# A change to a kernel

A Trainium2 kernel in raw Bass. Each change is traced through the code before it is run; then its result is given, and at the end why.

## The inputs

From the reference program:

~~~python
kernel_name = 'mk_xattn_ffn_d2_seqx_r4_91e8bc'
~~~

The reference program's inputs, by name, type and shape:

~~~text
x: float32 [4, 512, 512]
ctx_1024: float32 [4, 512, 256]
L0_xattn_in_proj_w: float32 [512, 256]
L0_xattn_conv_w: float32 [512, 1, 4]
L0_xattn_conv_b: float32 [512]
L0_xattn_x_proj_w: float32 [48, 512]
L0_xattn_dt_proj_w: float32 [512, 16]
L0_xattn_dt_proj_b: float32 [512]
L0_xattn_A_log: float32 [512, 16]
L0_xattn_D: float32 [512]
L0_ffn_Wr: float32 [512, 32]
L0_ffn_Wg: float32 [32, 512, 352]
L0_ffn_Wu: float32 [32, 512, 352]
L0_ffn_Wd: float32 [32, 352, 512]
L0_ffn_Wsg: float32 [512, 1408]
L0_ffn_Wsu: float32 [512, 1408]
L0_ffn_Wsd: float32 [1408, 512]
L0_ffn_Wse: float32 [512, 1]
L1_xattn_Wq: float32 [512, 512]
L1_xattn_bq: float32 [512]
L1_xattn_Wk: float32 [256, 512]
L1_xattn_bk: float32 [512]
L1_xattn_Wv: float32 [256, 512]
L1_xattn_bv: float32 [512]
L1_xattn_Wkv_dca: float32 [256, 1024]
L1_xattn_bkv_dca: float32 [1024]
L1_xattn_qn_w: float32 [32]
L1_xattn_qn_b: float32 [32]
L1_xattn_kn_w: float32 [32]
L1_xattn_kn_b: float32 [32]
L1_xattn_kn_dca_w: float32 [32]
L1_xattn_kn_dca_b: float32 [32]
L1_xattn_Wo: float32 [512, 512]
L1_xattn_bo: float32 [512]
L1_ffn_router_w: float32 [512, 32]
L1_ffn_router_bias: float32 [32]
L1_ffn_w_gate: float32 [32, 512, 256]
L1_ffn_w_up: float32 [32, 512, 256]
L1_ffn_w_down: float32 [32, 256, 512]
L1_ffn_sw_gate: float32 [512, 512]
L1_ffn_sw_up: float32 [512, 512]
L1_ffn_sw_down: float32 [512, 512]
~~~

## The kernel

This version passes the check below. Parts that the changes do not touch are left out, as marked.

~~~python
from contextlib import ExitStack
import numpy as np
import concourse.bass as bass
from concourse import mybir
F32 = mybir.dt.float32
BF16 = mybir.dt.bfloat16
I32 = mybir.dt.int32
ALU = mybir.AluOpType
ACT = mybir.ActivationFunctionType
AX_X = mybir.AxisListType.X
P = 128
B, S, H = 4, 512, 512
T = B * S
NT = T // P
# ... lines 15 to 51 left out
class Pools:
# ... lines 53 to 61 left out
    def sem0(self, name):
        self.from0.append(self.sem(name))
        return self.from0[-1]
# ... lines 65 to 110 left out
def mamba_stage(nc, pl0, c, I, D, x):
    with ExitStack() as ctx:
        pl = Pools(nc, ctx)
# ... lines 114 to 151 left out
        sem = {n: pl.sem0("m_" + n) for n in (
# ... lines 153 to 521 left out
                                              c["ident"][:, :], start=False, stop=t == TB - 1, skip_group_check=True)
                            else:
                                i = pe.transpose(ps_w[:, lt % 2, t * P:(t + 1) * P], gate[:, t, lt * P:(lt + 1) * P],
                                                 c["ident"][:, :])
                        i.then_inc(sem["tr"], 1)
                def softplus(b, ts):
                    for t in ts:
                        pe.wait_ge(sem["relu"], TB * (b + 1))
                        pe.wait_ge(sem["corr"], TB * b + t + 1)
                        pe.wait_ge(sem["ln"], TB * b + t + 1)
                        if t >= 2:
                            pe.wait_ge(sem["dt"], TB * b + t - 1)
                        pe.matmul(ps_w[:, t % 2, :], c["ident"][:, :], dt[:, b % 2, t, :], start=True, stop=False)
                        pe.matmul(ps_w[:, t % 2, :], minus[:, :], e1[:, t, :], start=False, stop=False)
                        pe.matmul(ps_w[:, t % 2, :], c["ident"][:, :], w1[:, t, :], start=False, stop=True)\
                          .then_inc(sem["dtsum"], 1)
                def total(it):
                    for h in range(2):
                        pe.wait_ge(sem["hc"], 2 * it + h + 1)
                        for t in range(h * HB, (h + 1) * HB):
                            i = pe.matmul(ps_y[:, t, :], c["ident"][:, :], hc[:, it % 2, t, :], start=False,
                                          stop=False, skip_group_check=True)
                        i.then_inc(sem["sum"], 1)
                pe.wait_ge(sem["win"], 16)
                project(0, range(TB))
                pe.wait_ge(sem["weights"], 16 * 7)
                pe.wait_ge(sem["diag"], 2 + TB * CONV + TB)
                pe.wait_ge(sem["pad"], 2)
                convolve(0, range(HB))
                rows(0)
                steps(0, range(TB))
                through(0)
                for it in range(N_IT):
                    b, n = it // NST, it % NST
                    if b > 0:
                        if n == 0:
                            turned(b - 1, (0, 1))
                            through(b)
                        if n == 1:
                            turned(b - 1, (2, 3))
                    if b < B - 1:
                        if n == 3:
                            project(b + 1, (0, 1))
                        if n == 4:
                            project(b + 1, (2, 3))
                        if n == 5:
                            convolve(b + 1, (0, 1))
                        if n == 6:
                            convolve(b + 1, (2, 3))
                        if n == 8:
                            rows(b + 1)
                        if n == 9:
                            steps(b + 1, (0, 1))
                        if n == 10:
                            steps(b + 1, (2, 3))
                        if n == 12:
                            softplus(b + 1, range(TB))
                    total(it)
                turned(B - 1, (0, 1))
                turned(B - 1, (2, 3))
def select(dve, pause, step, ts, vals, m8, k, W, seg, gt, eq, cnt, cum):
    flat = "p t e -> p (t e)"
    at = slice(ts[0], ts[-1] + 1)
    gt, eq, cum, seg, cnt = gt[:, at, :], eq[:, at, :], cum[:, at, :], seg[:, at, :], cnt[:, at]
    pause()
    for j in ts:
        step(dve.max(m8[:, j, :], vals[:, j, :]), wait=j == ts[-1])
    vals = vals[:, at, :]
    kth = bc(m8[:, at, k - 1], 2, W)
    step(dve.tensor_tensor(gt, vals, kth, ALU.is_gt), wait=False)
    step(dve.tensor_tensor(eq, vals, kth, ALU.is_equal))
    step(dve.tensor_reduce(cnt, gt, AX_X, ALU.add), wait=False)
    step(dve.tensor_tensor_scan(cum.rearrange(flat), seg.rearrange(flat), eq.rearrange(flat), 0.0, ALU.mult, ALU.add))
    step(dve.tensor_tensor(cum, cum, bc(cnt, 2, W), ALU.add))
    step(dve.scalar_tensor_tensor(out=eq.rearrange(flat), in0=cum.rearrange(flat), scalar=float(k),
                                  in1=eq.rearrange(flat), op0=ALU.is_le, op1=ALU.mult))
    step(dve.tensor_tensor(gt, gt, eq, ALU.add))
def route_stage(nc, c, I, D, x, L, route, ahead=None, out=None):
    K, FS = (K0, FS0) if L == 0 else (K1, FS1)
    FC = FS // P
# ... lines 602 to 607 stand in the diff
    with ExitStack() as ctx:
        pl = Pools(nc, ctx)
        ctx.callback(pl.clear)
        sb = lambda n, shape, dt=F32: pl.sb(R + n, shape, dt)
        wr = sb("wr", [P, KH, NR]) if L == 0 else route["wr"]
        wg = sb("wg", [P, KH, FS]) if L == 1 else route["wg"]
        wu = sb("wu", [P, KH, FS]) if L == 1 else route["wu"]
        wd = sb("wd", [P, FC, H])
        if L == 0:
            xn, xnT = route["xn"], route["xnT"]
        else:
            xn = sb("xn", [P, NT, XW])
            xnT = sb("xnT", [P, B, KH, S])
        h = sb("h", [P, FC, S])
        sg = sb("sg", [P, 2, S])
        if L == 0:
            st = sb("st", [P, TB, 6])
            mv = sb("mv", [P, 2, TB, 2])
            ve = sb("ve", [P, 2, TB])
            rs = sb("rs", [P, 2, TB])
            late = h[:, FC - 3:FC, :].rearrange("p f s -> p (f s)")
            lgs = late[:, 0:NT * NR].rearrange("p (t e) -> p t e", e=NR)
            eq = late[:, NT * NR:NT * (NR + E)].rearrange("p (t e) -> p t e", e=E)
            m8 = late[:, NT * (NR + E):NT * (NR + E + 8)].rearrange("p (t e) -> p t e", e=8)
            mx, cnt = (late[:, NT * (NR + E + i):NT * (NR + E + i + 1)] for i in (8, 9))
        else:
            eq = h[:, 2, :].rearrange("p (t e) -> p t e", e=E)
            m8 = sb("m8", [P, NT, 8])
            mx = sb("mx", [P, NT])
            cnt = sb("cnt", [P, NT])
            base = sb("base", [P, E])
        sc = sb("sc", [P, NT, E])
        sel = sb("sel", [P, NT, E])
        hit = sb("hit", [P, TB, K, E])
        cum = hit[:, :, :, :].rearrange("p t k e -> p (t k) e")[:, 0:NT, :]
        pos = sb("pos", [P, NT, E])
        k8 = sb("k8", [P, TB, 8])
        selb = sb("selb", [P, NT, E], BF16)
        earlier = sb("earlier", [P, NT, E], BF16)
        allb = sb("allb", [P, E], BF16)
        gate = sb("gate", [P, NT])
        tk = sb("tk", [P, TB, K])
        token_i = sb("token_i", [P, NT], I32)
        seg = sb("seg", [P, NT, E])
        seg_t = sb("seg_t", [P, E, NT], BF16)
        few = seg[:, 0:2 * TB, :].rearrange("p (a t) e -> p a t e", a=2)
        if L == 1:
            bias = route["bias"]
            seg8 = sb("seg8", [P, NT, GR])
            sb_ = pos
            pr = h[:, 1, :].rearrange("p (i g) -> p i g", i=4)
            gs = sb("gs", [P, NT, GR])
            gm = sb("gm", [P, NT, GR])
            geq = sb("geq", [P, NT, GR])
            gcum = sb("gcum", [P, NT, GR])
            ones_e = sb("ones_e", [P, E])
            past = sb("past", [P, E])
            ti = sb("ti", [P, E], I32)
            tf = sb("tf", [P, E])
            tcum = sb("tcum", [P, E])
            te = sb("te", [P, 2])
            tei = sb("tei", [P, 2], I32)
        ps_t = pl.ps(R + "ps_t", [P, 2, S])
        ps_r = pl.ps(R + "ps_r", [P, 512])
        ps_p = pl.ps(R + "ps_p", [P, 512])
        ps_g = pl.ps(R + "ps_g", [P, 2, S])
        ps_u = pl.ps(R + "ps_u", [P, 2, S])
        ps_l = (ps_r, ps_p)
        lgT = [v[:, :, :].rearrange("p t e -> p (t e)") for v in (pos, sel)] if L == 0 else [sg[:, i, :] for i in range(2)]
        sem = {n: pl.sem(R + n) for n in (
            "win", "winfirst", "wdin", "wrin", "stats", "ve", "rs", "xn", "tr", "xnT", "logits", "lgT", "back", "lg", "centred", "score", "gate",
            "chain", "sel", "pos", "idx", "idx0", "g", "u", "sg", "h", "down", "xadd", "eid", "eidout", "iota", "ones", "seg", "xout", "ahead")}
        sem["scat"] = pl.sem0(R + "scat")
        tiled = "(k p) n -> p k n"
        FIRST = 3 if L == 0 else 0
        parts = ((0, FIRST * P), (FIRST * P, FS)) if L == 0 else ((0, FS),)
        win = (sem["winfirst"], sem["win"]) if L == 0 else (sem["win"],)
        pl.start_at_one()
        with nc.Block() as block:
            @block.sync
            def _(sp):
                if L == 0:
                    sp.dma_start(wr[:, :, :], I["wr0"].rearrange(tiled, p=P)).then_inc(sem["wrin"], 16)
                for which, (f0, f1) in enumerate(parts):
                    for w, name in ((wg, "wsg"), (wu, "wsu")):
                        sp.dma_start(w[:, :, f0:f1], I[f"{name}{L}"][:, f0:f1].rearrange(tiled, p=P)).then_inc(win[which], 16)
                sp.dma_start(wd[:, :, :], I[f"wsd{L}"].rearrange(tiled, p=P)).then_inc(sem["wdin"], 16)
                if L == 0:
                    A, W, loads = route["A"], route["W"], [0]
                    def load(dst, src):
                        sp.dma_start(dst, src).then_inc(sem["ahead"], 16)
                        loads[0] += 1
                    for b in range(B):
                        sp.wait_ge(sem["xadd"], 1 + TB * (b + 1))
                        sp.dma_start(D["x0"][b * S:(b + 1) * S, :].rearrange("(t p) h -> p t h", p=P),
                                     x[:, b * TB:(b + 1) * TB, :]).then_inc(sem["xout"], 16)
                        if b == 0:
                            sp.wait_ge(sem["scat"], 16 * NT * K)
                            tile_weights(I, W[0], 0, load)
                            sp.wait_ge(sem["u"], 1 + FC)
                            load(A["wk"], I["wkv"][:, 0:H].rearrange(tiled, p=P))
                            load(A["bk"], I["bkv"][:, 0:H].to_broadcast([P, H]))
                            load(A["bq"], I["bq"].to_broadcast([P, H]))
                            sp.wait_ge(sem["xout"], 1 + 16)
                            load(A["wkd"], I["wkvd"][:, 0:H].rearrange(tiled, p=P))
                            load(A["wvd"], I["wkvd"][:, H:].rearrange(tiled, p=P))
                        if b == 1:
                            sp.wait_ge(sem["u"], 1 + 2 * FC)
                            load(A["wq"], I["wq"].rearrange(tiled, p=P))
                            sp.wait_ge(sem["xout"], 1 + 32)
                            load(A["bkd"], I["bkvd"][:, 0:H].to_broadcast([P, H]))
                            for k in range(KC):
                                load(A["ctxd1"][:, k, :, :], I["ctxT"][k * P:(k + 1) * P, :]
                                     .rearrange("p (b s) -> p b s", b=B)[:, :, S2:])
                        if b == 2:
                            sp.wait_ge(sem["u"], 1 + B * FC)
                            load(A["row0"], D["xs0"][0:P, :])
                            tile_weights(I, W[1], 1, load)
                            for t in range(1, ROWS0):
                                load(route["xs"][:, t, :], D["xs0"][t * P:(t + 1) * P, :])
                            sp.wait_ge(sem["xout"], 1 + 48)
                            load(A["ctxT"], I["ctxT"][:, 0:S].rearrange(tiled, p=P))
                    sp.wait_ge(sem["xout"], 1 + 16 * B)
                    sp.wait_ge(sem["ahead"], 1 + 16 * loads[0])
                else:
                    sp.dma_start(out[T:T + P, :].rearrange("p (a z) -> p a z", z=P), bc(c["zeros"][:, :], 1, H // P))\
                      .then_inc(sem["xout"], 16)
                    sp.wait_ge(sem["eid"], 1 + 1)
                    sp.dma_start(D["expert"].rearrange("(p a) o -> p (a o)", a=2), tei[:, :]).then_inc(sem["eidout"], 16)
                    for e in range(AHEAD):
                        expert_weights(sp, I, ahead, e, e, sem["ahead"])
                    for b in range(B):
                        sp.wait_ge(sem["xadd"], 1 + TB * (b + 1))
                        sp.dma_start(out[b * S:(b + 1) * S, :].rearrange("(t p) h -> p t h", p=P),
                                     x[:, b * TB:(b + 1) * TB, :]).then_inc(sem["xout"], 16)
                    sp.wait_ge(sem["eidout"], 1 + 16)
                    sp.wait_ge(sem["ahead"], 1 + 48 * AHEAD)
                    sp.wait_ge(sem["xout"], 1 + 16 * (B + 1))
            @block.gpsimd
            def _(pool):
                pool.memset(seg[:, :, :], 1.0).then_inc(sem["ones"], 1)
                pool.memset(seg_t[:, :, :], 1.0).then_inc(sem["ones"], 1)
                if L == 1:
                    pool.memset(seg8[:, :, :], 1.0).then_inc(sem["ones"], 1)
                pool.wait_ge(sem["ones"], 1 + 2 + L)
                pool.memset(seg[:, :, 0], 0.0).then_inc(sem["seg"], 1)
                pool.memset(seg_t[:, :, 0], 0.0).then_inc(sem["seg"], 1)
                if L == 1:
                    pool.memset(seg8[:, :, 0], 0.0).then_inc(sem["seg"], 1)
                each = 1 if L == 0 else 2
                pool.iota(token_i[:, :], [[each * P, NT]], base=1, channel_multiplier=each).then_inc(sem["iota"], 1)
                for b in range(B if L == 0 else 0):
                    pool.wait_ge(sem["ve"], 1 + b + 1)
                    pool.tensor_tensor(rs[:, b % 2, :], ve[:, b % 2, :], c["minus_half"][:, 0:TB], ALU.pow).then_inc(sem["rs"], 1)
                for t in range(NT):
                    if L == 1 and t < TB:
                        pool.wait_ge(sem["idx0"], 1 + t + 1)
# ... lines 765 to 770 stand in the diff
                pool.wait_ge(sem["scat"], 16 * NT * K)
            @block.scalar
            def _(act):
                def turned(b):
                    for t in range(b * TB, (b + 1) * TB):
                        act.wait_ge(sem["tr"], 1 + t + 1)
                        act.activation(xnT[:, b, :, (t % TB) * P:(t % TB + 1) * P],
                                       ps_t[:, t % 2, :].rearrange("p (k s) -> p k s", s=P), ACT.Copy).then_inc(sem["xnT"], 1)
                def row_logits(b):
                    act.wait_ge(sem["logits"], 1 + b + 1)
                    if b >= 2:
                        act.wait_ge(sem["back"], 1 + b - 1)
                    top = NR if L == 0 else P
                    act.activation(lgT[b % 2][0:top, :], ps_l[b % 2][0:top, :], ACT.Copy).then_inc(sem["lgT"], 1)
                def scores(b):
                    act.wait_ge(sem["back"], 1 + b + 1)
                    back = ps_l[b % 2][:, 0:TB * NR].rearrange("p (t e) -> p t e", e=NR)
                    if L == 0:
                        act.activation(lgs[:, b * TB:(b + 1) * TB, :], back, ACT.Copy).then_inc(sem["lg"], 1)
                    else:
                        act.activation(sc[:, b * TB:(b + 1) * TB, :], back, ACT.Sigmoid).then_inc(sem["lg"], 1)
                def gated(b, f):
                    n = FC * b + f
                    act.wait_ge(sem["g"], 1 + n + 1)
                    if f >= 2:
                        act.wait_ge(sem["h"], 1 + n - 1)
                    else:
                        act.wait_ge(sem["h"], 1 + FC * b)
                    act.activation(sg[:, f % 2, :], ps_g[:, f % 2, :], ACT.Silu).then_inc(sem["sg"], 1)
                for b in range(B):
                    turned(b)
                    if L == 1 and b > 0:
                        scores(b - 1)
                    row_logits(b)
                    if L == 0 and b > 0:
                        scores(b - 1)
                    if b < FIRST:
                        gated(0, b)
                scores(B - 1)
                if L == 0:
                    act.wait_ge(sem["lg"], 1 + B)
                    act.activation(gate[:, :], lgs[:, :, E], ACT.Sigmoid).then_inc(sem["gate"], 1)
                    act.wait_ge(sem["centred"], 1 + 1)
                    act.activation(sc[:, :, :], sc[:, :, :], ACT.Exp).then_inc(sem["score"], 1)
                for b in range(B):
                    for f in range(FIRST if b == 0 else 0, FC):
                        gated(b, f)
            @block.vector
            def _(dve):
                done = [0]
                def step(ins, wait=True):
                    ins.then_inc(sem["chain"], 1)
                    done[0] += 1
                    if wait:
                        dve.wait_ge(sem["chain"], 1 + done[0])
                    return ins
                def pause():
                    dve.sem_inc(c["held"], 1)
                def statistics(b):
                    for j in range(TB):
                        if b > 0:
                            dve.wait_ge(sem["stats"], 1 + 2 * TB * b)
                        dve.bn_stats(st[:, j, :], x[:, b * TB + j, :]).then_inc(sem["stats"], 1)
                    dve.wait_ge(sem["stats"], 1 + 2 * TB * b + TB)
                    for j in range(TB):
                        if b >= 2:
                            dve.wait_ge(sem["xn"], 1 + TB * (b - 1))
                        dve.bn_aggr(mv[:, b % 2, j, :], st[:, j, :]).then_inc(sem["stats"], 1)
                    dve.wait_ge(sem["stats"], 1 + 2 * TB * (b + 1))
                    if b >= 2:
                        dve.wait_ge(sem["rs"], 1 + b - 1)
                    dve.tensor_scalar(ve[:, b % 2, :], mv[:, b % 2, :, 1], LN_EPS, None, ALU.add).then_inc(sem["ve"], 1)
                def normalised(b):
                    if L == 0:
                        dve.wait_ge(sem["rs"], 1 + b + 1)
                    for j in range(TB):
                        t = b * TB + j
                        mean, scale = (mv[:, b % 2, j, 0:1], rs[:, b % 2, j:j + 1]) if L == 0 else \
                            (route["ln"][:, t, 0:1], route["ln"][:, t, 2:3])
                        dve.tensor_scalar(xn[:, t, 0:H], x[:, t, :], mean, scale,
                                          ALU.subtract, ALU.mult).then_inc(sem["xn"], 1)
                def product(b, f):
                    n = FC * b + f
                    dve.wait_ge(sem["sg"], 1 + n + 1)
# ... lines 855 to 859 left out
                def slots_of(b, base1, between=None):
# ... lines 861 to 887 left out
                    step(dve.tensor_scalar(scat[:, bt, 0:K], tk[:, :, :], -1.0, None, ALU.add), wait=False)
                    dve.tensor_copy(xn[:, bt, H + K:H + 2 * K], ks).then_inc(sem["idx"], 1)
                def first_slots(base1):
                    for t in range(TB):
# ... lines 892 to 901 left out
                        step(dve.tensor_scalar(scat[:, t, 0:K], tk[:, t, :], -1.0, None, ALU.add), wait=False)
# ... lines 903 to 1033 left out
            def _(pe):
                if L == 0:
                    pe.wait_ge(sem["wrin"], 1 + 16)
                def turn(b):
# ... lines 1038 to 1090 left out
                for b in range(B):
                    turn(b)
# ... lines 1093 to 1150 left out
def expert_stage0(nc, c, I, D, x, A, first, xs):
# ... lines 1152 to 1163 left out
    with ExitStack() as ctx:
        pl = Pools(nc, ctx)
# ... lines 1166 to 1178 left out
        which = pl.sb("e0_which", [P, 1])
# ... lines 1180 to 1199 left out
        sem = {n: pl.sem0("e0_" + n) for n in (
# ... lines 1201 to 1554 left out
def expert_stage1(nc, c, I, D, x, ends, W, out):
    with ExitStack() as ctx:
        pl = Pools(nc, ctx)
# ... lines 1558 to 1585 left out
        sem = {n: pl.sem("e1_" + n) for n in ("ids", "w0", "w1", "w2", "w3", "ready", "tr", "xsT", "gu", "sg", "h",
                                              "htr", "hT", "down", "yo", "added", "preset", "iota", "named", "chosen", "first", "dest")}
        landed = [sem[f"w{s}"] for s in range(RING)]
        rows_in = [pl.sem0(f"e1_rows{q}") for q in range(RING)]
        half_out = [pl.sem0(f"e1_out{a}") for a in range(2)]
# ... lines 1591 to 1597 left out
        with nc.Block() as block:
            @block.sync
            def _(sp):
                sp.dma_start(ids[0:1, :], D["expert"][0:NTILE1, :].rearrange("n o -> o n")).then_inc(sem["ids"], 16)
                def announce(s, turn):
                    hold(sp, landed[s], 1 + 48 * (turn + (1 if s >= AHEAD else 0)), c["held"])
# ... lines 1604 to 1785 left out
def attention_stage(nc, c, I, D, x, A, ln1, wr1, bias1):
# ... lines 1787 to 1829 left out
    with ExitStack() as ctx:
        pl = Pools(nc, ctx)
# ... lines 1832 to 1866 left out
        sem = {n: pl.sem0("a_" + n) for n in (
# ... lines 1868 to 1871 left out
        xin = [pl.sem0(f"a_xin{b}") for b in range(B)]
        tile_in = [pl.sem0(f"a_tilein{j}") for j in range(TB)]
        xsum = [pl.sem0(f"a_xsum{b}") for b in range(B)]
# ... lines 1875 to 2690 left out
def program(nc, I, out, upto=9):
    with ExitStack() as ctx:
        pl = Pools(nc, ctx)
# ... lines 2694 to 2706 left out
        with ExitStack() as held:
# ... lines 2708 to 2710 left out
            with ExitStack() as early:
# ... lines 2712 to 2716 left out
                route0 = {"scat": scat0, "xnT": xnT0, "A": A, "W": first, "xs": xs0,
# ... lines 2718 to 2726 left out
        if upto >= 5:
            route1 = {"ln": ln1, "wr": wr1, "bias": bias1, "scat": pl.sb("scat1", [P, NT, K1], I32), "ends": pl.sb("ends", [1, 1 + E], I32)}
# ... lines 2729 to 2769 left out
    I = {k: nc.dram_tensor("in_" + k, v.shape, mybir.dt.from_np(v.dtype), kind="ExternalInput").ap()
         for k, v in host.items()}
# ... lines 2772 to 2775 left out
~~~

## The check

Each version is built for the chip and then run in the instruction-level simulator with its race detector on. The run must end, and the outputs must be finite and agree with the reference within bounds. A version can fail by a data race, a semaphore race, a deadlock, NaN or inf, wrong values, a read of memory that it has not written, or a refusal by the build. The simulator fills memory that was never written with NaN and refuses most reads of bytes that still belong to an earlier tile.

## Change 1, to the kernel above

~~~diff
--- before.py
+++ after.py
@@ -602,6 +602,7 @@
     NR = E + 1 if L == 0 else E
     R = f"r{L}_"
     slots = D["xs0"] if L == 0 else D["xs1"]
+    FLYING = 2
     nslot = NSLOT0 if L == 0 else NSLOT1
     scat = route["scat"]
     XU = H + 2 * K + 1
@@ -765,6 +766,9 @@
                     else:
                         pool.wait_ge(sem["idx"], 1 + t // TB + 1 - L)
                     for k in range(K):
+                        n = t * K + k
+                        if n >= FLYING:
+                            pool.wait_ge(sem["scat"], 16 * (n - FLYING + 1))
                         pool.indirect_dma_start(slots[:, :], bass.IndirectOffsetOnAxis(scat[:, t, k:k + 1], 0),
                                                 xn[:, t, 0:XU], None, bounds_check=nslot - 1, oob_is_err=False)\
                             .then_inc(sem["scat"], 16)
~~~

### Trace

1. Hunk one adds the constant `FLYING = 2` in `route_stage`. It touches no buffer. Hunk two, in the gpsimd stream, computes `n = t * K + k` and, from n = 2, adds `pool.wait_ge(sem["scat"], 16 * (n - FLYING + 1))` before each `indirect_dma_start`. It touches semaphore `scat` and the timing of the scatters. Both hunks serve L = 0 and L = 1.

2. Names. `FLYING` is set before the block functions that close over it. `n` is a new local of the gpsimd function; the `n` in `gated` and `product` belongs to other functions, and no printed gpsimd line reads an outer `n`. `K` is fixed by `K, FS = ...`. All are Python integers when the stream is built, so the wait has a constant operand and no new tensor operand exists.

3. Base value. Most semaphores here are waited at `1 + ...` after `pl.start_at_one()`, but `sem["scat"] = pl.sem0(R + "scat")` is kept apart, and the passing waits are `pool.wait_ge(sem["scat"], 16 * NT * K)` on Pool and the same value on SP. `scat` therefore counts from 0, with 16 per scatter. The new threshold has no `1 +`, which agrees.

4. Deadlock? First trips: n = 0 and n = 1 issue without the new wait. At n = 2 the value is 16 * 1 = 16, with two scatters issued, so 32 will arrive. At n = 3 the value is 32, with 48 to come. In the middle, n = 20 waits for 304, with 320 to come. The last, n = NT*K - 1, waits for 16 * (NT*K - 2), with 16 * (NT*K - 1) to come. Each need is covered by DMAs already issued by the same stream, and a DMA in flight needs nothing further from Pool. The earlier waits on `idx0` and `idx` come from Vector, which depends on Pool's `seg`, `iota` and `rs`, all issued before this loop. No printed line closes a cycle.

5. Can the new wait be met by different increments? Take n = 2. Scatters 0 and 1 are both issued, nothing between them waits on `scat`, and both carry `.then_inc(sem["scat"], 16)`. The threshold is 16. The Trainium skill's page "DMA: Bandwidth & Descriptors" says that a DMA's 16 is made of single increments from up to 16 engines that finish independently, and that with two DMAs in flight on one semaphore a wait for the earlier one's count can pass on the later one's early increments. So 16 may be 16 from scatter 0, or for instance 10 from scatter 0 and 6 from scatter 1.

6. Does issue order on one queue rescue it? Both go out on the Pool queue. The same page says that two DMAs through the same engine are not ordered in their writes and that nothing orders DMAs across the 16 engines. For these two scatters, with nothing ordering one after the other, the full total is the only value that identifies completion. At n = 2 the full total would be 32, and 16 is short of it.

7. Repetition. At n = 3, scatters 0, 1 and 2 are issued and the wait is for 32. Scatter 2 was issued after a wait that proved nothing about which of 0 and 1 had ended, so all three may be in flight. The middle trip n = 20 has the same form: 304 out of a possible 320. Every added wait sits one scatter below the issued total, so every one is ambiguous, in both layers.

8. Comparison with the old waits. `16 * NT * K` is the full total, which only all scatters together can reach. On SP, `xout` is waited at `1 + 16`, `1 + 32`, `1 + 48`, each the full total issued at that point. Elsewhere slots, halves or tiles have their own semaphores: `rows_in`, `half_out`, `tile_in`. None of the printed waits of this kind stops one DMA short of the total; the added one does.

9. Is data harmed? The wait guards no buffer reuse: `xn` rows and `scat` columns are not rewritten by Pool in this loop, and the final wait still covers every scatter. Values should therefore stay right, since the only effect is that issue is throttled. The check, however, fails a version for a semaphore race by itself.

10. Other neighbours. Throttling delays the final total, hence SP's `tile_weights` in L = 0, but that is still ordered by the same wait. No space changes, and no PSUM is touched.

11. Weighing: no deadlock, no data race and no wrong values follow. The ambiguous wait on `scat` is present from n = 2 in L = 0 on any schedule. The forecast is a semaphore race reported at the first added wait. The remaining doubt is whether the detector treats two scatters of one Pool queue as ordered.

Verdict before the run: it fails with a semaphore race (chance of passing: 17 in 100).

### Result

The version failed with a semaphore race.

~~~text
SemaphoreRace: Pool (I-3748) waits for semaphore $139 r0_scat >= 16, which can be met by Pool (I-3742) (incremented it to 16) and also by Pool (I-3745) (incremented it to 32): on hardware the wait may pass after either.
~~~

## Trying a fix

Step 5 found this: I-3748 is the n = 2 wait for 16, while scatters I-3742 (total 16) and I-3745 (total 32) are both in flight on r0_scat. The repair must wait only for the full issued total, so Pool can drain scatters in groups of FLYING.

~~~diff
--- before.py
+++ after.py
@@ -768,6 +768,6 @@
                     for k in range(K):
                         n = t * K + k
-                        if n >= FLYING:
-                            pool.wait_ge(sem["scat"], 16 * (n - FLYING + 1))
+                        if n >= FLYING and n % FLYING == 0:
+                            pool.wait_ge(sem["scat"], 16 * n)
                         pool.indirect_dma_start(slots[:, :], bass.IndirectOffsetOnAxis(scat[:, t, k:k + 1], 0),
                                                 xn[:, t, 0:XU], None, bounds_check=nslot - 1, oob_is_err=False)\
~~~

Before scatter n, exactly n scatters have been issued, so 16 * n needs all of them, and every later increment is ordered after the wait. At n = 2 the wait is 32, at n = 4 it is 64. At most two scatters fly. The base stays 0 and the final waits stay whole, so no deadlock is added. The small risk is a fault in a left-out user of these buffers that the first race hid. Chance of passing: 93 in 100.

The patched version passed the check.

The run bears out the forecast: the race is gone and no second fault showed; the patched version was not run on a chip. The patch cures the fault, since each added wait asks for all 16 * n issued. It keeps the limit of two but gives up the sliding overlap: at even n, Pool waits for scatter n - 1 too, where the change meant to wait only for n - 2. No other printed wait needs mending. The try's "must wait only for the full issued total" is too strict: a semaphore for each of the two lanes would also remove the ambiguity.

## Why change 1 failed

The deciding rule: among DMA increments on one semaphore, a wait for at least a count is safe from an increment that it did not count only if that increment is ordered after the wait, or after the increments that were counted. The second scatter's is neither. The DMA page of the Trainium skill gives the ground, as step 5 sets out.

Before the change, the printed waits on `scat` asked for `16 * NT * K`, the total, which needs every scatter.

On a chip the wait could pass early, but it only throttles issue; no printed line reuses bytes on its strength.

The trace in hindsight. Step 5, with step 7 for the later trips, decided it, and both hold: every added wait sits one scatter below the issued total. The result settles the doubt closing step 11: the checker does not treat the increments of these two scatters on one Pool queue as ordered. Step 4 rested partly on Vector lines that are left out; the patched version ran to its end with waits at least as strict, which supports it. Step 9's claim that values stay right was not run for the failing version; for the patched version the check found them within bounds.

To carry over. When a wait is added to limit DMAs in flight, compare its threshold with the total already issued on that semaphore: if it is smaller, the DMAs beyond the count can help to meet it, unless their increments are ordered after the counted ones. Where they are not, wait for the full issued total, or, to keep a sliding window, give each lane its own semaphore.
